# A change to a kernel

A Trainium2 kernel in raw Bass for eight cores. Each change is traced through the code before it is run; then its result is given, and at the end why.

## The inputs

The reference program's inputs, by name, type and shape, before any split over the cores:

~~~text
x: float32 [128, 64, 256]
fside_16xSxS_0: float32 [16, 64, 64]
cond_64: float32 [128, 64]
mask_BxS_bk0: bool [128, 64]
mask_BxS_bf1: bool [128, 64]
L0_cond_g_in: float32 [256]
L0_cond_null_attn_bias: float32 [16]
L0_cond_Wq: float32 [256, 1024]
L0_cond_Wkv: float32 [256, 128]
L0_cond_Wo: float32 [1024, 256]
L0_cond_g_out: float32 [256]
L1_cond_g_norm: float32 [256]
L1_cond_Wq: float32 [256, 1024]
L1_cond_Wkv: float32 [256, 128]
L1_cond_q_scale: float32 [64]
L1_cond_k_scale: float32 [64]
L1_cond_null_attn_bias: float32 [16]
L1_cond_w0: float32 [1, 256]
L1_cond_b0: float32 [256]
L1_cond_g0: float32 [256]
L1_cond_w1: float32 [256, 256]
L1_cond_b1: float32 [256]
L1_cond_g1: float32 [256]
L1_cond_w2: float32 [256, 16]
L1_cond_b2: float32 [16]
L1_cond_Wout: float32 [1024, 256]
L1_cond_g_out: float32 [256]
L2_cond_wt: float32 [8, 256]
L2_cond_wg: float32 [8, 64]
L2_cond_w_gate: float32 [8, 256, 128]
L2_cond_w_up: float32 [8, 256, 128]
L2_cond_w_down: float32 [8, 128, 256]
L2_cond_sw_gate: float32 [256, 256]
L2_cond_sw_up: float32 [256, 256]
L2_cond_sw_down: float32 [256, 256]
L3_cond_g_in: float32 [256]
L3_cond_null_attn_bias: float32 [16]
L3_cond_Wq: float32 [256, 1024]
L3_cond_Wkv: float32 [256, 128]
L3_cond_Wo: float32 [1024, 256]
L3_cond_g_out: float32 [256]
~~~

## The kernel

This version passes the check below. Parts that the changes do not touch are left out, as marked.

~~~python
from contextlib import ExitStack
import concourse.bass as bass
from concourse import mybir
CORES = 8
P = 128
D = 256
KC = D // P
S = 64
B_ALL = 128
B = B_ALL // CORES
DH = 64
H = 16
NP = H // 2
SEQ = P // S
TPG = 4
GW = TPG * P
NG = B * S // GW
NT = NG * TPG
HALF = H // 2
# ... lines 20 to 23 left out
NCH = E + SM // M
G64 = 64
NPOS = 2 * S
BIG = 1e30
# ... lines 28 to 34 left out
I32 = mybir.dt.int32
F32R = mybir.dt.float32r
BF16 = mybir.dt.bfloat16
U8 = mybir.dt.uint8
# ... lines 39 to 41 left out
ATTENTIONS = ["L0", "L1", "L3"]
UNITS = [(name, g) for name in ATTENTIONS for g in range(NG)]
MOE_AFTER = 2 * NG
MOE_TILES = MOE_AFTER * TPG
LAST_UNIT = len(UNITS) - 1
LAST_TILE = len(UNITS) * TPG - 1
# ... lines 48 to 54 left out
ITEMS = {"L0": ITEMS_PLAIN, "L1": ITEMS_COSINE, "L3": ITEMS_PLAIN}
def items_of(u):
    return [item for item in ITEMS[UNITS[u][0]] if not (u == MOE_AFTER and item[0] == "xT")]
STEPS_BEFORE = [sum(len(items_of(v)) for v in range(u)) for u in range(len(UNITS))]
def nth_item(u, kind, n):
    return STEPS_BEFORE[u] + items_of(u).index((kind, n))
# ... lines 61 to 68 left out
def after(u):
    return None if u in (MOE_AFTER - 1, LAST_UNIT) else u + 1
def spread(u):
    return after(u) is not None and UNITS[u + 1][0] == UNITS[u][0] and u in (0, MOE_AFTER)
def late(u):
    return after(u) is not None and not spread(u)
def follows_late(u):
    return before(u) is not None and late(u - 1)
# ... lines 77 to 81 left out
TAIL = [slice(0, 2), slice(2, 3), slice(3, 4)]
# ... lines 83 to 86 left out
def program(nc, a, out):
    ctx = ExitStack()
    with ctx:
        def sb(name, shape, dt=F32):
            return ctx.enter_context(nc.sbuf_tensor(name, shape, dt))
        def ps(name, shape, dt=F32):
            return ctx.enter_context(nc.psum_tensor(name, shape, dt))
        def sem(name):
            return ctx.enter_context(nc.semaphore(name))
        def split(name, shape):
            return [sb(f"{name}_{part}", shape, F32R) for part in ("high", "low")]
        X = sb("X", [P, NT, D])
        wq_landing = sb("wq_landing", [P, KC, H * DH])
        wkv_landing = sb("wkv_landing", [P, KC, 2 * DH])
        SMALL = dict(gout=D, gin=KC, nv_col=1, kv_col=1, nk=DH, ks=DH, qs=DH, bnull=H)
        def attention_set(which):
            w = dict(wo=sb(f"wo_{which}", [P, NP, D])[:, :, :], bias=sb(f"bias_{which}", [P, H, S])[:, :, :])
# ... lines 104 to 109 left out
        W = {"L0": early_w, "L1": late_w, "L3": late_w}
        wq_parts = split("wq", [P, KC, H * DH])
# ... lines 112 to 118 left out
        qT = sb("qT", [P, 2, NP, GW])
        kBD = sb("kBD", [P, 2, TPG, SEQ, 2, S])
        vBD = sb("vBD", [P, 2, TPG, SEQ, 2, DH])
        v_sb = sb("v_sb", [P, TPG, DH])
        xn = sb("xn", [P, TPG, D])
        kvT = xn[:, 0:2, :].rearrange("p t d -> p (t d)")
        kd = xn[:, 2:4, :].rearrange("p t (u r d) -> p (t u) r d", u=2, r=2)
        xT_parts = [split(f"xT_{par}", [P, KC, GW]) for par in ("even", "odd")]
# ... lines 127 to 135 stand in the diff
        stats = sb("stats", [P, 2 * TPG, 6])
        mv = sb("mv", [P, 2 * TPG, 2])
        rstd = sb("rstd", [P, 2 * TPG])
        shift_x = sb("shift_x", [P, TPG])
        rs_in = sb("rs_in", [P, TPG * H])
        rs_a = sb("rs_a", [P, TPG * H])
        rs_b = sb("rs_b", [P, TPG * H])
        qr = sb("qr", [P, 2, TPG, HALF])
# ... lines 144 to 148 left out
        lower = sb("lower", [P, E, E])
        cond_logits = sb("cond_logits", [P, NT, E])
        selE = sb("selE", [3 * E, E, P], BF16)
        w3T = [sb(f"w3T_{par}", [3 * E, GW], BF16)[:, :] for par in ("even", "odd")]
        compare = xn[:, 0:2, :].rearrange("p t (u e f) -> p t u e f", e=E, f=E)
        gt, ge = compare[:, 0], compare[:, 1]
        small = xn[:, 2:4, :].rearrange("p t d -> p (t d)")[:, 0:11 * TPG * E].rearrange("p (n t e) -> p n t e", t=TPG, e=E)
        lg, ex, score, rank, wgt, left = [small[:, n] for n in range(6)]
# ... lines 157 to 165 stand in the diff
            oT = attention("oT", [P, 2, NP, P])
        down_low = sb("down_low", [P, NCH, D], F32R)
        hid_parts = [[sb(f"hid_{part}_{n}", [P, GW], F32R)[:, :] for n in range(2)] for part in ("high", "low")]
        shared_parts = split("shared", [P, 2, KC, SM // M, M])
        down_high = sb("down_high", [P, NCH, D], F32R)
        w_gate = wq_landing[:, :, :].rearrange("p k (e m) -> p k e m", e=E)
        w_down = early_w["wo"]
# ... lines 173 to 179 left out
        down_parts, s_down_parts = [[part[:, chunks] for part in (down_high, down_low)] for chunks in (slice(0, E), slice(E, NCH))]
# ... lines 181 to 189 left out
        w2_sb = tmp[:, 1280:1280 + KC * H].rearrange("p (k n) -> p k n", k=KC)
# ... lines 191 to 197 left out
        b2_col = tmp[0:H, 1984:1985]
        null_col = tmp[0:H, 1985:1986]
        pos_i = tmp[:, 1986:1987]
        pos_f = tmp[:, 1987:1988]
        rel_sb = h_exp[0:H, 0:NPOS]
        row_w0, row_b0, row_g0, row_b1 = [sq[:, n // 2, (n % 2) * D:(n % 2 + 1) * D] for n in range(4)]
        rel_rows = late_w["bias"]
        scores_ps = ps("scores_ps", [P, H, S])
# ... lines 206 to 211 left out
        gate_ps = [scores_ps[:, n * 8:n * 8 + 8, :].rearrange("p h j -> p (h j)") for n in range(2)]
# ... lines 213 to 221 left out
        qss_ps = [spare_y[:, 0:TPG * HALF], pair_ps[:, 0, 0:TPG * HALF]]
        rel_dram = nc.dram_tensor("rel_dram", [H, NPOS], F32, kind="Internal").ap()
# ... lines 224 to 228 left out
        w_proj_landed = {n: sem(f"w_proj_landed_{n}") for n in ATTENTIONS}
        w_rest_landed = {n: sem(f"w_rest_landed_{n}") for n in ATTENTIONS}
        PROJ_LOADS = {"L0": 4 * 16, "L1": 7 * 16, "L3": 4 * 16}
        REST_LOADS = {"L0": 7 * 16, "L1": 5 * 16, "L3": 7 * 16}
# ... lines 233 to 238 left out
        mask_landed = sem("mask_landed")
# ... lines 240 to 264 left out
        xn_ready = sem("xn_ready")
        xn_shared = sem("xn_shared")
        xT_high = sem("xT_high")
        proj_done = sem("proj_done")
        proj_free = [sem(f"proj_free_{n}") for n in ("even", "odd")]
        kd_ready = sem("kd_ready")
        squared = sem("squared")
# ... lines 272 to 278 stand in the diff
        shifted = sem("shifted")
        exp_done = sem("exp_done")
        rc_ready = sem("rc_ready")
        pr_ready = sem("pr_ready")
        prT_done = sem("prT_done")
        prT_ready = sem("prT_ready")
        pv_done = sem("pv_done")
# ... lines 286 to 308 left out
        block = ctx.enter_context(nc.Block())
# ... lines 310 to 312 left out
        def _(sp):
            names = {"L0": dict(gin="L0_cond_g_in", wq="L0_cond_Wq", wkv="L0_cond_Wkv", wo="L0_cond_Wo",
                                gout="L0_cond_g_out", bnull="L0_cond_null_attn_bias"),
                     "L1": dict(gin="L1_cond_g_norm", wq="L1_cond_Wq", wkv="L1_cond_Wkv", wo="L1_cond_Wout",
# ... lines 317 to 319 left out
            def load_x(g):
                for half in range(2):
                    tiles = slice(half * TPG // 2, (half + 1) * TPG // 2)
                    sp.dma_start(group(g)[:, tiles, :], x_dram[g][:, tiles, :]).then_inc(x_landed[g][half], 16)
            def load_projections(name):
                w, s, n = W[name], names[name], w_proj_landed[name]
# ... lines 326 to 330 left out
                if name == "L1":
# ... lines 332 to 334 left out
            def load_rest(name):
                w, s, n = W[name], names[name], w_rest_landed[name]
                sp.dma_start(w["bnull"], rows(a[s["bnull"]], P, 0, 0, [[1, H]])).then_inc(n, 16)
                if name != "L1":
                    for half in range(SEQ):
                        sp.dma_start(w["bias"][half * S:half * S + S], a["fside_16xSxS_0"].rearrange("h i j -> i h j")
# ... lines 341 to 348 left out
            for dst, src in ((cond_sb, cond), (wt_sb, a["L2_cond_wt"]), (wg_sb, a["L2_cond_wg"])):
                sp.dma_start(dst, src).then_inc(router_landed, 16)
            for dst, src in ((row_w0, "w0"), (row_b0, "b0"), (row_g0, "g0"), (row_b1, "b1"), (row_g1, "g1")):
                sp.dma_start(dst, rows(a["L1_cond_" + src], P, 0, 0, [[1, D]])).then_inc(pos_landed, 16)
            sp.dma_start(w1_sb, a["L1_cond_w1"].rearrange("(k p) n -> p k n", p=P)).then_inc(pos_landed, 16)
            sp.dma_start(w2_sb, a["L1_cond_w2"].rearrange("(k p) n -> p k n", p=P)).then_inc(pos_landed, 16)
            for dst, src in ((b2_col, "b2"), (null_col, "null_attn_bias")):
# ... lines 356 to 365 stand in the diff
            sp.wait_ge(lgt_stored, 16)
            for half in range(SEQ):
                sp.dma_start(cond_logits[half * S:half * S + S],
                             bass.AP(lgt_dram.tensor, half * E, [[0, S], [SEQ * E, NT], [1, E]])).then_inc(lgt_landed, 16)
            sp.wait_ge(prep_ready, 1)
            load_projections("L1")
            sp.wait_ge(rel_ready, 1)
            sp.dma_start(rel_dram, rel_sb).then_inc(rel_stored, 16)
            sp.wait_ge(rel_stored, 16)
            for half in range(SEQ):
                sp.dma_start(rel_rows[half * S:half * S + S],
                             bass.AP(rel_dram.tensor, 0, [[1, S], [NPOS, H], [1, S]])).then_inc(rel_landed, 16)
            load_rest("L1")
# ... lines 379 to 405 left out
        def _(pe):
# ... lines 407 to 409 left out
            def keep_busy(bank, par, products):
                for _ in range(products):
                    nc.tensor.matmul(bank, ident[:, :], kBD[:, par, 0:2].rearrange("p t b h j -> p (t b h j)"), start=True, stop=True)
# ... lines 413 to 431 left out
            def pos_product(n):
                pe.wait_ge(pos_hT, n + 1)
                for k in range(KC):
# ... lines 435 to 437 left out
                    else:
                        last = nc.tensor.matmul(spare_y[0:H, 0:NPOS], w2_sb[:, k, :], hT_pos[:, k, :],
                                                start=(k == 0), stop=(k == KC - 1))
                last.then_inc(setup_pe, 1)
            def bias_rows(half):
                pe.wait_ge(const_ready, 2)
                pe.wait_ge(rel_landed, 16 * SEQ)
# ... lines 445 to 448 left out
                nc.tensor.matmul(proj_ps[:, :], reverse[:, :],
                                 rel_rows[:, half * HALF:(half + 1) * HALF, :].rearrange("p h j -> p (h j)"),
                                 start=True, stop=True).then_inc(setup_pe, 1)
            def item(u, kind, n):
                par, bank = u % 2, bank_of(u, kind, n)
# ... lines 454 to 460 left out
                elif kind == "kv":
                    pe.wait_ge(prep_kv_ready, ATTENTIONS.index(UNITS[u][0]) + 1)
# ... lines 463 to 466 left out
                elif kind == "q" and n == 0:
                    pe.wait_ge(prep_high, KC * 2 * (ATTENTIONS.index(UNITS[u][0]) + 1))
# ... lines 469 to 487 left out
                else:
# ... lines 489 to 493 left out
                    for i, (lhsT, rhs) in enumerate(steps):
# ... lines 495 to 497 left out
                        if kind == "q" and n == 0 and i == 2 * KC:
                            pe.wait_ge(prep_ready, ATTENTIONS.index(UNITS[u][0]) + 1)
                        last = nc.tensor.matmul(out_bank, lhsT, rhs, start=(i == 0), stop=(i == len(steps) - 1))
                last.then_inc(proj_done, 1)
            def query_sums(u, n):
# ... lines 503 to 509 left out
                for t in range(TPG):
                    at = t * HALF + 2 * n % HALF
                    last = nc.tensor.matmul(qss_ps[half][:, at:at + 2], sq[:, n % 2, t * P:(t + 1) * P], pair_ones[:, :],
                                            start=True, stop=True)
                last.then_inc(sq_used, 1)
            def scores(u, t, half):
                tile, par = u * TPG + t, u % 2
                if t == 0 and half == 0:
# ... lines 518 to 529 stand in the diff
                if tile:
                    pe.wait_ge(prT_ready, 2 * (tile - 1) + half + 1)
                for n in range(half * NP // 2, (half + 1) * NP // 2):
                    last = nc.tensor.transpose(prT_ps[:, n, :], pr[:, 2 * n:2 * n + 2, :].rearrange("p h j -> p (h j)"),
                                               ident[:, :])
                last.then_inc(prT_done, 1)
            def values(tile, b):
                u, t = divmod(tile, TPG)
# ... lines 538 to 545 left out
                nc.tensor.matmul(pv_ps, vBD[:, u % 2, t, b].rearrange("p h d -> p (h d)"), prT[:, :, b * S:(b + 1) * S],
                                 start=True, stop=True).then_inc(pv_done, 1)
            def out_projection(tile, part, parts=2):
                w = W[UNITS[tile // TPG][0]]
                if part == 0:
                    if tile < 3:
                        pe.wait_ge(*((pos_arg, 2), (pos_hT, 2), (rel_ready, 1))[tile])
                    if tile % (NG * TPG) == 0:
                        name = UNITS[tile // TPG][0]
# ... lines 555 to 564 left out
            def step(u, t):
                tile = u * TPG + t
                behind = t if before(u) is None else TPG
                first = t == 0 and follows_late(u)
                values_due = behind >= 2 and not first
# ... lines 570 to 576 left out
                if first:
# ... lines 578 to 596 left out
                if t == TPG - 1 and late(u):
# ... lines 598 to 603 left out
                    for b in range(SEQ):
# ... lines 605 to 626 left out
            def front(g, i):
                par, x, bank = g % 2, group(g) if g < NG else xn, front_bank(g, i)
# ... lines 629 to 641 left out
                elif i == 2:
                    steps = [(w[:, k, :], b[:, k, :]) for k in range(KC) for w, b in passes(wtT, xT_parts[par])]
# ... lines 644 to 654 left out
            def gate_up(g, c, products=range(2)):
                chunk, par = g * NCH + c, g % 2
# ... lines 657 to 667 left out
                if chunk < 2:
                    pe.wait_ge(scores_used, 2 * (MOE_TILES - 1) + c + 1)
                    pe.wait_ge(prT_ready, 2 * (MOE_TILES - 1) + c + 1)
                else:
                    pe.wait_ge(hid_ready, chunk - 1)
                for which in products:
                    bank, done = ((gate_ps[c % 2], gate_done), (up_ps[c % 2], up_done))[which]
                    steps = [(w[:, k, :], b[:, k, :]) for k in range(KC) for w, b in passes(weights[which], xT_parts[par])]
# ... lines 676 to 685 left out
            def down(g, c):
# ... lines 687 to 690 left out
                if chunk == 0:
                    pe.wait_ge(early_split, KC + 2)
                    pe.wait_ge(oT_ready, 2 * MOE_TILES)
                    pe.wait_ge(y_ready, MOE_TILES)
# ... lines 695 to 697 left out
                for t in range(TPG):
                    hidden = [part[c % 2][:, t * P:(t + 1) * P] for part in hid_parts]
                    steps = passes(hidden, weights)
                    for n, (lhsT, rhs) in enumerate(steps):
                        last = nc.tensor.matmul(down_ps[t // 2][:, t % 2, :], lhsT, rhs, start=(c == 0 and t % 2 == 0 and n == 0),
                                                stop=(c == NCH - 1 and n == len(steps) - 1), skip_group_check=True)
                last.then_inc(down_done, 1)
            def experts():
                end = MOE_TILES
# ... lines 707 to 714 left out
                for n in range(SEQ):
# ... lines 716 to 723 left out
                for g in range(NG):
                    for c in range(NCH):
# ... lines 726 to 738 left out
                        if c in FRONT_AT[1:] and g + 1 < NG:
                            front(g + 1, FRONT_AT.index(c))
                        if c in AFTER_AT and g == NG - 1:
                            front(NG, AFTER_AT.index(c))
# ... lines 743 to 761 left out
            for u in range(MOE_AFTER, len(UNITS)):
# ... lines 763 to 776 left out
        def _(sa):
# ... lines 778 to 780 left out
            def fill_bias(half):
                sa.wait_ge(setup_pe, 7 + half)
                heads = slice(half * HALF, (half + 1) * HALF)
                nc.scalar.activation(W["L1"]["bias"][:, heads, :].rearrange("p h j -> p (h j)"), proj_ps[:, :], ACT.Copy
                                     ).then_inc(bias_filled, 1)
            def prepare(name, kind, k):
                sa.wait_ge(w_proj_landed[name], PROJ_LOADS[name])
                if name == "L1":
# ... lines 789 to 794 left out
                nc.scalar.activation(parts[0][:, k, :], raw[:, k, :], ACT.Copy, scale=W[name]["gin"][:, k:k + 1]
# ... lines 796 to 804 left out
            def split_early_high(n):
# ... lines 806 to 808 left out
                else:
                    sa.wait_ge(w_down_landed, 16)
                    half = slice((n - KC) * E // 2, (n - KC + 1) * E // 2)
                    high, whole = down_parts[0][:, half], w_down[:, half]
                nc.scalar.activation(high, whole, ACT.Copy).then_inc(early_high, 1)
            def normalised_x(u, tiles=range(TPG)):
                sa.wait_ge(norm_ready, u + 1)
                if u:
                    kind = "kT" if UNITS[u - 1][0] == "L1" else "kvt"
                    sa.wait_ge(proj_done, nth_item(u - 1, kind, 0) + 1)
                for t in tiles:
                    ins = nc.scalar.activation(xn[:, t, :], X[:, (u % NG) * TPG + t, :], ACT.Identity,
                                                bias=shift_x[:, t:t + 1], scale=rstd[:, TPG + t:TPG + t + 1])
                    if t == shared_x(u).start - 1:
                        ins.then_inc(xn_ready, 1)
            def item(u, kind, n):
                name, par, bank = UNITS[u][0], u % 2, bank_of(u, kind, n)
                if kind == "kvt":
                    if name != "L1":
                        sa.wait_ge(proj_free[bank_of(u, "kv", 0)], nth_in_bank(u, "kv", 0) + 1)
                        src = kvT[0:DH, :].rearrange("p (t b j) -> p t b j", t=TPG, b=SEQ)
                        for h in range(2):
                            nc.scalar.activation(kBD[h * DH:(h + 1) * DH, par, :, :, h, :], src, ACT.Copy)
# ... lines 832 to 835 left out
                elif kind == "kv":
                    scale = 1.0 if name == "L1" else kscale[:, :]
                    sa.wait_ge(prep_kv_ready, ATTENTIONS.index(name) + 1)
                    sa.wait_ge(const_ready, 3)
                    nc.scalar.activation(kvT, proj_banks[bank], ACT.Identity, bias=W[name]["kv_col"], scale=scale
                                         ).then_inc(proj_free[bank], 1)
                elif kind == "kT":
                    src = proj_banks[bank].rearrange("p (t b j) -> p t b j", t=TPG, b=SEQ)
                    nc.scalar.activation(kBD[0:S, par, :, :, 0, :], src[0:S], ACT.Copy)
                    nc.scalar.activation(kBD[S:P, par, :, :, 1, :], src[S:P], ACT.Copy).then_inc(proj_free[bank], 1)
                else:
                    nc.scalar.activation(qT[:, par, n, :], proj_banks[bank], ACT.Copy).then_inc(proj_free[bank], 1)
# ... lines 848 to 852 left out
            def place_values(u):
# ... lines 854 to 856 left out
                for b in range(SEQ):
                    for r in range(2):
                        last = nc.scalar.activation(vBD[r * S:(r + 1) * S, u % 2, :, b, r, :], v_sb[b * S:(b + 1) * S], ACT.Copy)
                last.then_inc(v_ready, 1)
            def take_out(tile, b):
                name = UNITS[tile // TPG][0]
# ... lines 863 to 865 left out
                nc.scalar.activation(oT[:, tile % 2, :, b * S:(b + 1) * S], pv_ps, ACT.Identity, bias=W[name]["nv_col"]
# ... lines 867 to 873 left out
            def exponentials(tile, half):
                heads = slice(half * HALF, (half + 1) * HALF)
                sa.wait_ge(shifted, 2 * tile + half + 1)
                nc.scalar.activation(sc[:, heads, :], sc[:, heads, :], ACT.Exp).then_inc(exp_done, 1)
            def take_probs(tile, half):
                sa.wait_ge(prT_done, 2 * tile + half + 1)
                part = slice(half * NP // 2, (half + 1) * NP // 2)
                nc.scalar.activation(prT[:, part, :], prT_ps[:, part, :], ACT.Copy).then_inc(prT_ready, 1)
            def step(u, t):
                tile = u * TPG + t
                behind = t if before(u) is None else TPG
                first = t == 0 and follows_late(u)
                out_due = behind >= 2 and not first
# ... lines 887 to 901 left out
                if t == TPG - 1 and late(u):
# ... lines 903 to 907 left out
                    for b in range(SEQ):
# ... lines 909 to 911 left out
                elif first:
# ... lines 913 to 918 left out
                elif tile == MOE_TILES - 1:
# ... lines 920 to 939 left out
                if behind >= 2 and not first:
                    take_y(tile - 2)
            def unit(u):
                for t in range(TPG):
                    step(u, t)
                    if u == 1 and t == 0:
                        for k in range(KC):
                            prepare("L1", "kv", k)
                    if u == 1 and t % 2 == 0:
                        prepare("L1", "q", t // 2)
# ... lines 950 to 993 left out
            def experts():
                end = MOE_TILES
# ... lines 996 to 1003 left out
                for b in range(SEQ):
# ... lines 1005 to 1008 left out
                for g in range(NG):
                    for c in range(NCH):
# ... lines 1011 to 1015 left out
                        if g + 1 < NG:
                            if c in FRONT_AT:
                                front(g + 1, FRONT_AT.index(c))
# ... lines 1019 to 1026 left out
                        if g == NG - 1 and c in AFTER_AT:
                            front(NG, AFTER_AT.index(c))
# ... lines 1029 to 1040 left out
            for u in range(MOE_AFTER, len(UNITS)):
                unit(u)
            for b in range(SEQ):
# ... lines 1044 to 1046 left out
            for b in range(SEQ):
# ... lines 1048 to 1050 left out
        def _(pool):
            links = [0]
            def linked(ins):
                links[0] += 1
                ins.then_inc(pool_link, 1)
                pool.wait_ge(pool_link, links[0])
            def select(ap, pattern, base=0, op=ALU.not_equal, fill=1.0, per_partition=1):
                return nc.gpsimd.affine_select(out=ap, in_=ap, compare_op=op, fill=fill, base=base, pattern=pattern,
                                               channel_multiplier=per_partition)
            def constants():
                linked(nc.gpsimd.memset(ident[:, :], 0.0))
                select(ident[:, :], [[-1, P]]).then_inc(const_ready, 1)
# ... lines 1063 to 1065 left out
                for half in range(2):
                    part = slice(half * S, (half + 1) * S)
                    linked(select(reverse[part, part], [[1, S]], base=1 - S))
                nc.gpsimd.iota(pos_i.bitcast(I32), pattern=[[0, 1]], base=S - 1, channel_multiplier=-1).then_inc(const_ready, 1)
# ... lines 1070 to 1072 left out
                nc.gpsimd.memset(kBD[:, :, :, :, :, :].rearrange("p q t b r j -> p (q t b r j)"), 0.0)
                nc.gpsimd.memset(vBD[:, :, :, :, :, :].rearrange("p q t b r j -> p (q t b r j)"), 0.0).then_inc(const_ready, 1)
            def router_constants():
                linked(nc.gpsimd.memset(identb[:, :], 0.0))
                linked(select(identb[:, :], [[-1, P]]))
                linked(nc.gpsimd.memset(lower[:, :, :], 1.0))
                linked(select(lower[:, :, :], [[1, E], [-1, E]], op=ALU.is_gt, fill=0.0, per_partition=0))
                linked(nc.gpsimd.memset(selE[:, :, :], 0.0))
                for n in range(2):
                    linked(select(selE[:, :, :], [[-1, E], [0, P]], base=-n * E))
                select(selE[:, :, :], [[-1, E], [0, P]], base=-2 * E).then_inc(sel_ready, 1)
                pool.wait_ge(sel_ready, 1)
            def bias_less_null(name):
                pool.wait_ge(w_rest_landed[name], REST_LOADS[name])
                w = W[name]
# ... lines 1088 to 1109 stand in the diff
                nc.gpsimd.tensor_tensor(sc[:, heads, :], sc[:, heads, :], mx[:, heads].unsqueeze(2).to_broadcast([P, HALF, S + 1]),
                                        ALU.subtract).then_inc(shifted, 1)
            def normalise(tile, half):
                heads = slice(half * HALF, (half + 1) * HALF)
                pool.wait_ge(rc_ready, 2 * tile + half + 1)
                if tile:
                    pool.wait_ge(prT_done, 2 * (tile - 1) + half + 1)
                null_logits(heads)
                nc.gpsimd.tensor_tensor(pr[:, heads, :], sc[:, heads, 0:S], rc[:, heads].unsqueeze(2).to_broadcast([P, HALF, S]),
                                        ALU.mult).then_inc(pr_ready, 1)
# ... lines 1120 to 1150 stand in the diff
                        for n in range(KC):
                            split_early_low(n)
                    if u == MOE_AFTER - 1:
                        for n in range(KC, KC + 2):
                            split_early_low(n)
            def split_early_low(n):
                pool.wait_ge(early_high, n + 1)
                if n < KC:
                    (high, low), whole = [part[:, n] for part in up_parts], w_up[:, n]
                else:
                    pool.wait_ge(prT_done, 2 * MOE_TILES)
                    half = slice((n - KC) * E // 2, (n - KC + 1) * E // 2)
                    (high, low), whole = [part[:, half] for part in down_parts], w_down[:, half]
# ... lines 1164 to 1169 stand in the diff
        def _(ve):
            class Links:
                n = 0
                def add(self, ins):
                    ins.then_inc(link, 1)
                    self.n += 1
                def wait(self):
                    ve.wait_ge(link, self.n)
            own = Links()
            tt, ts, stt = nc.vector.tensor_tensor, nc.vector.tensor_scalar, nc.vector.scalar_tensor_tensor
            def linked(ins):
                own.add(ins)
                own.wait()
            def rsqrt(n, result, between=()):
                v, r, s = rs_in[:, 0:n], rs_a[:, 0:n], rs_b[:, 0:n]
                others = list(between)
                def then(ins):
                    own.add(ins)
                    if others:
                        others.pop(0)()
                    own.wait()
                then(ts(r.bitcast(I32), v.bitcast(I32), 1, None, ALU.logical_shift_right))
                then(ts(s.bitcast(I32), r.bitcast(I32), -1.0, RSQRT_MAGIC, ALU.mult, ALU.add))
                for step in range(3):
                    then(tt(r, s, s, ALU.mult))
                    then(stt(r, r, -0.5, v, ALU.mult, ALU.mult))
                    then(stt(s if step < 2 else result, r, 1.5, s, ALU.add, ALU.mult))
                for other in others:
                    other()
            def router_operands():
# ... lines 1200 to 1202 left out
                for part in wtT:
                    for k in range(KC):
                        last = ts(part[:, k, :], ident[:, :], 0.0, None, ALU.mult)
                linked(last)
                src = y_ps[:, 2 * P:2 * P + KC * E].rearrange("p (k e) -> p k e", k=KC)
                linked(nc.vector.tensor_copy(wtT[0][:, :, 0:E], src))
                tt(wtT[1][:, :, 0:E], src, wtT[0][:, :, 0:E].bitcast(F32), ALU.subtract).then_inc(router_ready, 1)
# ... lines 1210 to 1212 left out
            def pos_norm(n, between=()):
                if n == 0:
                    ve.wait_ge(const_ready, 2)
                    ve.wait_ge(pos_landed, 16 * 9)
                    linked(nc.vector.tensor_copy(pos_f, pos_i.bitcast(I32)))
                    linked(stt(h_pos, row_w0, pos_f, row_b0, ALU.mult, ALU.add))
                else:
                    ve.wait_ge(setup_pe, 4)
                    linked(tt(h_pos, spare_y[:, 0:D], row_b1, ALU.add))
                linked(nc.vector.bn_stats(stats[:, 0, :], h_pos))
                linked(nc.vector.bn_aggr(mv[:, 0, :], stats[:, 0, :]))
                linked(ts(rs_in[:, 0:1], mv[:, 0, 1:2], EPS, None, ALU.add))
                rsqrt(1, rstd[:, 0:1], between)
                own.wait()
                linked(ts(h_pos, h_pos, mv[:, 0, 0:1], rstd[:, 0:1], ALU.subtract, ALU.mult))
                tt(h_pos, h_pos, (row_g0, row_g1)[n], ALU.mult).then_inc(pos_arg, 1)
            def pos_silu(n):
                ve.wait_ge(pos_exp, n + 1)
                linked(ts(h_exp, h_exp, 1.0, None, ALU.add))
                linked(nc.vector.reciprocal(h_exp, h_exp))
                tt(h_pos, h_pos, h_exp, ALU.mult).then_inc(pos_h, 1)
# ... lines 1234 to 1236 left out
            def pos_bias():
                ve.wait_ge(setup_pe, 6)
                ts(rel_sb, spare_y[0:H, 0:NPOS], b2_col, null_col, ALU.add, ALU.subtract).then_inc(rel_ready, 1)
            def prepare(name, kind, k):
                w, layer = W[name], ATTENTIONS.index(name)
                ve.wait_ge(w_proj_landed[name], PROJ_LOADS[name])
                if kind == "kv" and k == 0:
                    ts(w["kv_col"][0:DH], w["kv_col"][0:DH], 0.0 if name == "L1" else -(DH ** -0.5), None, ALU.mult)
                    ts(w["kv_col"][DH:P], w["kv_col"][DH:P], -1.0, None, ALU.mult)
                raw, parts = projections[kind]
                ve.wait_ge(prep_high, KC * (2 * layer + (kind == "q")) + k + 1)
                ins = stt(parts[1][:, k, :], raw[:, k, :], w["gin"][:, k:k + 1], parts[0][:, k, :].bitcast(F32),
                          ALU.mult, ALU.subtract)
                if k == KC - 1:
                    ins.then_inc(prep_kv_ready if kind == "kv" else prep_ready, 1)
            def null_key(between):
                w = W["L1"]
                ve.wait_ge(w_proj_landed["L1"], PROJ_LOADS["L1"])
                square = ksb[:, 0, :]
                linked(tt(square, w["nk"], w["nk"], ALU.mult))
                linked(nc.vector.tensor_reduce(kss[:, 0:1], square, AX_X, ALU.add))
                linked(ts(rs_in[:, 0:1], kss[:, 0:1], TINY_SQ, None, ALU.max))
                rsqrt(1, krn[:, 0:1], between)
                own.wait()
                linked(stt(w["ks"], w["ks"], TEMPERATURE, w["qs"], ALU.mult, ALU.mult))
                linked(stt(w["nk"], w["nk"], krn[:, 0:1], w["ks"], ALU.mult, ALU.mult))
            def split_low(n):
                parts, whole = expert_weights[n]
                ve.wait_ge(moe_high, KC * (n + 1))
                for k in range(KC):
                    last = tt(parts[1][:, k], whole[:, k], parts[0][:, k].bitcast(F32), ALU.subtract)
# ... lines 1268 to 1283 left out
            def norm_x(u, between=()):
# ... lines 1285 to 1287 left out
                stt(shift_x[:, :], mv[:, TPG:2 * TPG, 0], -1.0, rstd[:, TPG:2 * TPG], ALU.mult, ALU.mult).then_inc(norm_ready, 1)
            def normalised_x(u):
                own.wait()
                if u:
                    ve.wait_ge(proj_done, nth_item(u - 1, "kT" if UNITS[u - 1][0] == "L1" else "kvt", 0) + 1)
                for t in shared_x(u):
                    last = ts(xn[:, t, :], tile_of_x(u, t), mv[:, TPG + t, 0:1], rstd[:, TPG + t:TPG + t + 1],
                              ALU.subtract, ALU.mult)
                last.then_inc(xn_shared, 1)
            def norms(first, n, between=()):
                own.wait()
                linked(ts(rs_in[:, 0:n], mv[:, first:first + n, 1], EPS, None, ALU.add))
                rsqrt(n, rstd[:, first:first + n], between)
                own.wait()
            def centred(u, t):
                stt(y_sb[:, u % 2, t, :], y_of(u, t), mv[:, t, 0:1], W[UNITS[u][0]]["gout"], ALU.subtract, ALU.mult)
            def y_of(u, t):
                return y_bank(LAST_TILE) if u * TPG + t == LAST_TILE else y_sb[:, u % 2, t, :]
            def y_stats(u, first, last, centre):
                name = UNITS[u][0]
                if u % NG == 0 and first == 0:
# ... lines 1309 to 1313 left out
                for t in range(first, last + 1):
                    ins = nc.vector.bn_stats(stats[:, t, :], y_of(u, t))
                linked(ins)
                for t in range(first, last + 1):
                    ins = nc.vector.bn_aggr(mv[:, t, :], stats[:, t, :])
                own.add(ins)
                if centre:
                    own.wait()
                    for t in range(first, last + 1):
                        centred(u, t)
            def add_y(u, tiles=range(TPG)):
                for t in tiles:
                    x = tile_of_x(u, t)
                    last = stt(x, y_sb[:, u % 2, t, :], rstd[:, t:t + 1], x, ALU.mult, ALU.add)
# ... lines 1328 to 1331 left out
            def low_xT(u, n):
                bank = bank_of(u, "xT", n)
                ve.wait_ge(xT_high, nth_xT(u, n) + 1)
                tt(xnT[1][:, n, :], proj_banks[bank], xnT[0][:, n, :].bitcast(F32), ALU.subtract).then_inc(proj_free[bank], 1)
            def take_kv(u):
                cosine, bank = UNITS[u][0] == "L1", bank_of(u, "kvt", 0)
# ... lines 1338 to 1341 left out
                if cosine:
                    own.add(nc.vector.tensor_copy(ksb[:, :, :], kv[:, :, 0:DH]))
                nc.vector.tensor_copy(v_sb[:, :, :], kv[:, :, DH:2 * DH]).then_inc(proj_free[bank], 1)
            def keys(u):
                w = W["L1"]
                own.wait()
                linked(tt(ksq, ksb[:, :, :], ksb[:, :, :], ALU.mult))
                linked(nc.vector.tensor_reduce(kss[:, :], ksq, AX_X, ALU.add))
                linked(ts(rs_in[:, 0:TPG], kss[:, :], TINY_SQ, None, ALU.max))
                rsqrt(TPG, krn[:, :])
                linked(tt(ksb[:, :, :], ksb[:, :, :], krn[:, :].unsqueeze(2).to_broadcast([P, TPG, DH]), ALU.mult))
                linked(tt(ksb[:, :, :], ksb[:, :, :], w["ks"].unsqueeze(1).to_broadcast([P, TPG, DH]), ALU.mult))
                for r in range(2):
                    last = tt(kd[:, :, r, :], ksb[:, :, :], w["nk"].unsqueeze(1).to_broadcast([P, TPG, DH]), ALU.subtract)
                last.then_inc(kd_ready, 1)
            def query_norms(u, half, between=()):
                ve.wait_ge(sq_used, u % NG * NP + (half + 1) * NP // 2)
                n = TPG * HALF
# ... lines 1360 to 1362 left out
                own.wait()
            def late_projections(u):
                take_kv(u)
                if UNITS[u][0] == "L1":
# ... lines 1367 to 1369 left out
            def in_turn(steps):
                for each in steps:
                    each()
                    own.wait()
            def score_max(tile, half):
                u, t = divmod(tile, TPG)
                heads = slice(half * HALF, (half + 1) * HALF)
                cosine = UNITS[u][0] == "L1"
                def scaled():
                    ve.wait_ge(scores_done, 2 * tile + half + 1)
                    if tile:
# ... lines 1381 to 1396 stand in the diff
                    nc.vector.tensor_reduce(mx[:, heads], sc[:, heads, :], AX_X, ALU.max).then_inc(max_ready, 1)
                return ((scaled,) if cosine else ()) + (biased, top)
            def sums(tile, half):
                heads = slice(half * HALF, (half + 1) * HALF)
                def total():
                    ve.wait_ge(exp_done, 2 * tile + half + 1)
                    own.add(nc.vector.tensor_reduce(den[:, heads], sc[:, heads, :], AX_X, ALU.add))
                def inverse():
                    nc.vector.reciprocal(rc[:, heads], den[:, heads]).then_inc(rc_ready, 1)
                return total, inverse
            def step(u, t):
# ... lines 1408 to 1415 left out
                if t == 2 and prev is not None:
# ... lines 1417 to 1419 left out
                elif t == 0 and UNITS[u][0] == "L1":
# ... lines 1421 to 1442 left out
                else:
                    if t == TPG - 1 and late(u):
                        if u == 1:
                            prepare("L1", "q", 1)
                        for n in range(KC):
                            low_xT(u + 1, n)
                    if tile == MOE_TILES - 1:
# ... lines 1450 to 1452 left out
                    if prev is not None and t < 2 and not (t == 0 and follows_late(u)):
                        y_stats(prev, (0, 2)[t], t + 1, True)
                    in_turn(sums(tile, 1))
                    if prev is not None and t == 2:
# ... lines 1457 to 1459 left out
            def unit(u):
                for t in range(TPG):
                    step(u, t)
                    if u == 1 and t == 0:
                        for k in range(KC):
                            prepare("L1", "kv", k)
                        prepare("L1", "q", 0)
                if late(u):
                    late_projections(u + 1)
            def front_low(g, n):
                ve.wait_ge(xT_high, KC * (MOE_AFTER + g) + n + 1)
                tt(xT_parts[g % 2][1][:, n, :], front_bank(g, n), xT_parts[g % 2][0][:, n, :].bitcast(F32), ALU.subtract
                   ).then_inc(front_free, 1)
            def route_logits(g):
                ve.wait_ge(front_done, g * FRONT + 4)
                if g == 0:
                    ve.wait_ge(lgt_landed, 16 * SEQ)
                tt(lg, proj_ps[:, :].rearrange("p (t n) -> p t n", t=TPG)[:, :, 0:E], cond_logits[:, g * TPG:(g + 1) * TPG, :],
                   ALU.add).then_inc(front_free, 1)
                ve.wait_ge(front_free, g * FRONT + 4)
                linked(nc.vector.tensor_reduce(lmax, lg, AX_X, ALU.max))
                tt(lg, lg, lmax.to_broadcast([P, TPG, E]), ALU.subtract).then_inc(lg_ready, 1)
            def rank_experts(g):
                ve.wait_ge(ex_ready, g + 1)
                linked(nc.vector.tensor_reduce(lsum, ex, AX_X, ALU.add))
                linked(nc.vector.reciprocal(lrec, lsum))
                linked(tt(score, ex, lrec.to_broadcast([P, TPG, E]), ALU.mult))
                mine = score.unsqueeze(3).to_broadcast([P, TPG, E, E])
                other = score.unsqueeze(2).to_broadcast([P, TPG, E, E])
                tt(gt, other, mine, ALU.is_gt)
                linked(tt(ge, other, mine, ALU.is_ge))
                linked(tt(ge, ge, gt, ALU.subtract))
                linked(tt(ge, ge, lower[:, :, :].unsqueeze(1).to_broadcast([P, TPG, E, E]), ALU.mult))
                linked(tt(gt, gt, ge, ALU.add))
                linked(nc.vector.tensor_reduce(rank, gt, AX_X, ALU.add))
            def route(g):
                linked(ts(rank, rank, 2.0, None, ALU.is_lt))
                linked(tt(wgt, rank, score, ALU.mult))
                linked(nc.vector.tensor_reduce(wsum, wgt, AX_X, ALU.add))
                linked(ts(wsum, wsum, 1e-20, None, ALU.add))
                linked(nc.vector.reciprocal(wrec, wsum))
                linked(tt(wgt, wgt, wrec.to_broadcast([P, TPG, E]), ALU.mult))
                linked(nc.vector.tensor_copy(w3[:, :, 0:E], wgt))
                linked(tt(left, wgt, w3[:, :, 0:E], ALU.subtract))
                linked(nc.vector.tensor_copy(w3[:, :, E:2 * E], left))
                linked(tt(left, left, w3[:, :, E:2 * E], ALU.subtract))
                nc.vector.tensor_copy(w3[:, :, 2 * E:3 * E], left).then_inc(w3_ready, 1)
            def hidden(g, c):
# ... lines 1508 to 1510 left out
                linked(tt(act[c % 2], gate_ps[c % 2], act[c % 2], ALU.max))
                ins = tt(hid[c % 2], act[c % 2], up_ps[c % 2], ALU.mult)
                if c < E:
                    linked(ins)
                    ve.wait_ge(wb_done, g * E + c + 1)
                    ins = tt(hid[c % 2], hid[c % 2], wb_ps, ALU.mult)
                ins.then_inc(hid_ready, 1)
            def hidden_low(g, c):
# ... lines 1519 to 1522 left out
                tt(hid_parts[1][c % 2], hid[c % 2], hid_parts[0][c % 2].bitcast(F32), ALU.subtract).then_inc(hid_split, 1)
            def add_to_x(g):
                ve.wait_ge(down_done, (g + 1) * NCH)
                for half in range(2):
                    tiles = slice(half * TPG // 2, (half + 1) * TPG // 2)
                    tt(group(g)[:, tiles, :], down_ps[half], group(g)[:, tiles, :], ALU.add).then_inc(moe_done, 1)
            def experts():
# ... lines 1530 to 1536 left out
                for g in range(NG):
                    for c in range(NCH):
# ... lines 1539 to 1550 left out
                        if g + 1 < NG:
                            if c in FRONT_AT[:KC]:
                                front_low(g + 1, FRONT_AT.index(c))
# ... lines 1554 to 1566 left out
                        if g == NG - 1 and c in AFTER_AT:
                            front_low(NG, AFTER_AT.index(c))
# ... lines 1569 to 1593 left out
            for u in range(MOE_AFTER, len(UNITS)):
                unit(u)
            for tiles in TAIL:
                first, n = tiles.start, tiles.stop - tiles.start
                y_stats(LAST_UNIT, first, first + n - 1, False)
                norms(first, n, tuple(lambda t=t: centred(LAST_UNIT, t) for t in range(first, first + n)))
                add_y(LAST_UNIT, range(first, first + n)).then_inc(tail_done, 1)
SPLIT = ("x", "cond_64", "mask_BxS_bk0", "mask_BxS_bf1")
def kernel(**inputs):
# ... lines 1603 to 1608 left out
    cores = []
# ... lines 1610 to 1614 left out
    aps = {name[len("in_"):]: nc.dram_tensor(name, v.shape, mybir.dt.from_np(v.dtype), kind="ExternalInput").ap()
           for name, v in cores[0].items()}
    out = nc.dram_tensor("out", (B, S, D), F32, kind="ExternalOutput").ap()
# ... lines 1618 to 1620 left out
~~~

## The check

Each version is built for the chip and then run in the instruction-level simulator with its race detector on. The run must end, and the outputs must be finite and agree with the reference within bounds. A version can fail by a data race, a semaphore race, a deadlock, NaN or inf, wrong values, a read of memory that it has not written, or a refusal by the build. The simulator fills memory that was never written with NaN and refuses most reads of bytes that still belong to an earlier tile.

## Change 1, to the kernel above

~~~diff
--- before.py
+++ after.py
@@ -127,9 +127,9 @@
         xnT = xT_parts[0]
         y_sb = sb("y_sb", [P, 2, TPG, D])
         sq = sb("sq", [P, 2, GW])
-        mask_words = {kind: sb(f"mask_words_{kind}", [P, NT, S // 4], I32) for kind in ("bk0", "bf1")}
+        mask_words = {kind: sb(f"mask_words_{kind}", [SEQ, NT, S // 4], I32) for kind in ("bk0", "bf1")}
         mask_of = {"L0": "bk0", "L1": "bf1", "L3": "bk0"}
-        mk = sb("mk", [P, S])
+        seq_rows = sb("seq_rows", [SEQ, SEQ, S], BF16)
         mx = sb("mx", [P, H])
         den = sb("den", [P, H])
         rc = sb("rc", [P, H])
@@ -157,9 +157,9 @@
         lmax, lsum, lrec, wsum, wrec = [small[:, n, :, 0:1] for n in range(6, 11)]
         w3 = sb("w3", [P, TPG, 3 * E], BF16)[:, :, :]
         with ExitStack() as attention_only:
-            def attention(name, shape):
-                return attention_only.enter_context(nc.sbuf_tensor(name, shape, F32))
-            bm = attention("bm", [P, H, S])
+            def attention(name, shape, dt=F32):
+                return attention_only.enter_context(nc.sbuf_tensor(name, shape, dt))
+            mask_rows = {kind: attention(f"mask_rows_{kind}", [SEQ, NT, S], BF16) for kind in ("bk0", "bf1")}
             sc = attention("sc", [P, H, S + 1])
             pr = attention("pr", [P, H, S])
             prT = attention("prT", [P, NP, P])
@@ -272,7 +272,8 @@
         sq_used = sem("sq_used")
         qss_read = sem("qss_read")
         v_ready = sem("v_ready")
-        bm_ready = sem("bm_ready")
+        mask_ready = sem("mask_ready")
+        bias_ready = sem("bias_ready")
         scores_done = sem("scores_done")
         scores_used = sem("scores_used")
         max_ready = sem("max_ready")
@@ -356,10 +357,8 @@
                 sp.dma_start(dst, a["L1_cond_" + src].rearrange("(h o) -> h o", o=1)).then_inc(pos_landed, 16)
             load_x(1)
             for kind in ("bk0", "bf1"):
-                src = a["mask_BxS_" + kind].rearrange("(t b) j -> b t j", b=SEQ)
-                for half in range(SEQ):
-                    sp.dma_start(mask_words[kind][half * S:half * S + S],
-                                 src[half:half + 1].to_broadcast([S, NT, S // 4])).then_inc(mask_landed, 16)
+                sp.dma_start(mask_words[kind][:, :, :], a["mask_BxS_" + kind].rearrange("(t b) j -> b t j", b=SEQ)
+                             ).then_inc(mask_landed, 16)
             load_rest("L0")
             sp.wait_ge(logits_ready, 1)
             sp.dma_start(lgt_dram, logits_sb).then_inc(lgt_stored, 16)
@@ -518,12 +517,18 @@
                     pe.wait_ge(proj_free[bank_of(u, "q", NP - 1)], nth_in_bank(u, "q", NP - 1) + 1)
                 if tile:
                     pe.wait_ge(scores_used, 2 * (tile - 1) + half + 1)
+                if tile in (0, MOE_TILES) and half == 0:
+                    pe.wait_ge(mask_ready, 1 + tile // MOE_TILES)
+                name, g = UNITS[u]
+                nc.tensor.matmul(scores_ps[:, half * HALF:(half + 1) * HALF, :], seq_rows[:, :, :].rearrange("p b i -> p (b i)"),
+                                 mask_rows[mask_of[name]][:, g * TPG + t, :].unsqueeze(1).to_broadcast([SEQ, HALF, S]),
+                                 start=True, stop=False, skip_group_check=True)
                 for n in range(half * NP // 2, (half + 1) * NP // 2):
                     for b in range(SEQ):
                         last = nc.tensor.matmul(
                             scores_ps[b * S:(b + 1) * S, 2 * n:2 * n + 2, :].rearrange("p h j -> p (h j)"),
                             qT[:, par, n, t * P + b * S:t * P + (b + 1) * S],
-                            kBD[:, par, t, b].rearrange("p h j -> p (h j)"), start=True, stop=True)
+                            kBD[:, par, t, b].rearrange("p h j -> p (h j)"), start=False, stop=True, skip_group_check=True)
                 last.then_inc(scores_done, 1)
             def probs_transposed(tile, half):
                 pe.wait_ge(pr_ready, 2 * tile + half + 1)
@@ -1088,22 +1093,18 @@
                 linked(nc.gpsimd.tensor_tensor(w["bias"], w["bias"], w["bnull"].unsqueeze(2).to_broadcast([P, H, S]),
                                                ALU.subtract))
             def bias_causal(name, half):
-                linked(select(W[name]["bias"][half * S:(half + 1) * S], [[0, H], [-1, S]], op=ALU.is_ge, fill=-BIG))
-            def mask(tile):
-                name, g = UNITS[tile // TPG]
-                if tile == 0:
-                    pool.wait_ge(mask_landed, 16 * 2 * SEQ)
-                words = mask_words[mask_of[name]][:, g * TPG + tile % TPG, :]
-                linked(nc.gpsimd.tensor_scalar(mk[:, :], words.bitcast(U8), BIG, -BIG, ALU.mult, ALU.add))
-            def mask_and_bias(tile, half):
-                heads = slice(half * HALF, (half + 1) * HALF)
-                bias = W[UNITS[tile // TPG][0]]["bias"]
-                if tile:
-                    pool.wait_ge(max_ready, 2 * (tile - 1) + half + 1)
-                nc.gpsimd.tensor_tensor(bm[:, heads, :], bias[:, heads, :], mk[:, :].unsqueeze(1).to_broadcast([P, HALF, S]),
-                                        ALU.add).then_inc(bm_ready, 1)
+                return select(W[name]["bias"][half * S:(half + 1) * S], [[0, H], [-1, S]], op=ALU.is_ge, fill=-BIG)
+            def sequence_rows():
+                linked(nc.gpsimd.memset(seq_rows[:, :, :], 0.0))
+                linked(select(seq_rows[:, :, :], [[-1, SEQ], [0, S]]))
+            def masks(kinds):
+                pool.wait_ge(mask_landed, 16 * 2)
+                for kind in kinds:
+                    last = nc.gpsimd.tensor_scalar(mask_rows[kind][:, :, :], mask_words[kind][:, :, :].bitcast(U8), BIG, -BIG,
+                                                   ALU.mult, ALU.add)
+                last.then_inc(mask_ready, 1)
             def null_logits(heads):
-                nc.gpsimd.memset(sc[:, heads, S:S + 1], 0.0)
+                return nc.gpsimd.memset(sc[:, heads, S:S + 1], 0.0)
             def shift(tile, half):
                 heads = slice(half * HALF, (half + 1) * HALF)
                 pool.wait_ge(max_ready, 2 * tile + half + 1)
@@ -1120,31 +1121,24 @@
             def unit(u):
                 for t in range(TPG):
                     tile = u * TPG + t
-                    more = t < TPG - 1 or after(u) is not None
                     for half in range(2):
                         shift(tile, half)
-                    if more:
-                        mask(tile + 1)
                     for half in range(2):
                         normalise(tile, half)
-                        if more:
-                            mask_and_bias(tile + 1, half)
                     if tile == FILL_TILE + 1:
                         pool.wait_ge(bias_filled, 2)
                         pool.wait_ge(pr_ready, 2 * tile + 2)
-                        for half in range(SEQ):
-                            bias_causal("L1", half)
+                        linked(bias_causal("L1", 0))
+                        bias_causal("L1", 1).then_inc(bias_ready, 1)
+                        pool.wait_ge(bias_ready, 2)
             def chain(name, units):
                 bias_less_null(name)
                 for half in range(SEQ):
-                    bias_causal(name, half)
-                first = units[0] * TPG
-                mask(first)
-                if first:
+                    linked(bias_causal(name, half))
+                if units[0]:
                     pool.wait_ge(down_done, NG * NCH)
-                null_logits(slice(0, H))
-                for half in range(2):
-                    mask_and_bias(first, half)
+                    masks(("bk0",))
+                null_logits(slice(0, H)).then_inc(bias_ready, 1)
                 for u in units:
                     unit(u)
                     if u == MOE_AFTER - 2:
@@ -1164,6 +1158,8 @@
                 nc.gpsimd.tensor_tensor(low, whole, high.bitcast(F32), ALU.subtract).then_inc(early_split, 1)
             constants()
             router_constants()
+            sequence_rows()
+            masks(("bk0", "bf1"))
             chain("L0", range(MOE_AFTER))
             chain("L3", range(MOE_AFTER, len(UNITS)))
         @block.vector
@@ -1381,16 +1377,19 @@
                         ve.wait_ge(pr_ready, 2 * (tile - 1) + half + 1)
                     tt(sc[:, heads, 0:S], scores_ps[:, heads, :], qr[:, half, t, :].unsqueeze(2).to_broadcast([P, HALF, S]),
                        ALU.mult).then_inc(scores_used, 1)
+                name = UNITS[u][0]
+                bias = W[name]["bias"]
                 def biased():
-                    ve.wait_ge(bm_ready, 2 * tile + half + 1)
+                    if tile % (NG * TPG) == 0 and half == 0:
+                        ve.wait_ge(bias_ready, ATTENTIONS.index(name) + 1)
                     if cosine:
                         ve.wait_ge(scores_used, 2 * tile + half + 1)
-                        own.add(tt(sc[:, heads, 0:S], sc[:, heads, 0:S], bm[:, heads, :], ALU.add))
+                        own.add(tt(sc[:, heads, 0:S], sc[:, heads, 0:S], bias[:, heads, :], ALU.add))
                         return
                     ve.wait_ge(scores_done, 2 * tile + half + 1)
                     if tile:
                         ve.wait_ge(pr_ready, 2 * (tile - 1) + half + 1)
-                    tt(sc[:, heads, 0:S], scores_ps[:, heads, :], bm[:, heads, :], ALU.add).then_inc(scores_used, 1)
+                    tt(sc[:, heads, 0:S], scores_ps[:, heads, :], bias[:, heads, :], ALU.add).then_inc(scores_used, 1)
                 def top():
                     if not cosine:
                         ve.wait_ge(scores_used, 2 * tile + half + 1)
~~~

### Trace

1. The hunks in order.
- Buffers: `mask_words` becomes [2, 8, 16] I32 on two partitions. `mk` becomes `seq_rows` [2, 2, 64] BF16.
- Attention arena: `bm` gives way to two `mask_rows` [2, 8, 64] BF16, so `sc`, `pr`, `prT` and `oT` move down.
- Semaphores: `bm_ready` goes; `mask_ready` and `bias_ready` come.
- SP: two mask DMAs instead of four.
- PE `scores`: one mask product opens each half bank, and the score products accumulate onto it.
- Pool: `mask` and `mask_and_bias` go; `sequence_rows` and `masks` come; `bias_causal` returns its instruction.
- DVE `biased`: adds `W[name]["bias"]` directly.

2. Constants. B = 16, GW = 512, NG = 2, NT = 8, TPG = 4. Six units, MOE_AFTER = 4, MOE_TILES = 16.

3. Is the mask value right? `seq_rows` starts at 0. `select` with pattern [[-1,2],[0,64]] and multiplier 1 tests p - b != 0 and fills 1.0 where p = b. Output partition b*64+i therefore receives mask_rows[b, t, :]. The source view "(t b) j -> b t j" puts sequence 2t+b on partition b. U8 value 1 gives BIG - BIG = 0, and 0 gives -1e30, finite in BF16. The other row contributes 0 * -1e30 = 0. The values match the old mask.

4. Are shapes and operands legal? lhsT is [2,128] BF16, rhs [2,8,64] BF16 with a zero-step head dimension, and out [128,8,64] fp32 = 512 columns. That is one 2 KiB bank: half 0 is the first bank, half 1 the second. Both operands start at partition 0. Pool touches SBUF only. DVE reads one PSUM input and one SBUF input in L0/L3, and two SBUF inputs starting at partition 0 in L1.

5. Does accumulation hold? The Trainium skill's PSUM page says that `first_mm` clears the bits over the bank and the quadrants written, and that later products without it add where bits are set. The mask product writes 128 partitions x 512 columns with `start=True`, so every bit is set. The sixteen-quarter layout that follows (n = 0..3, b = 0..1, 128 columns on 64 partitions, `start=False`) adds once to each element. No second `start=True` falls in that bank between them. TensorE products complete in order. The wait on `scores_used` 2*(tile-1)+half+1 precedes the mask product, so the previous reader is clear.

6. L1 now scales the mask: `scores_ps * qr`. Could -1e30 * qr misbehave? qr is an inverse query norm, positive and of ordinary size, so the product stays hugely negative and finite. Column S holds the null logit 0, so the row maximum stays finite even for a fully masked row. exp gives 0. An unmasked entry adds exactly 0. Values hold.

7. `mask_landed`: two DMAs of 16, and the wait is 32. The full count means both have landed. SP prints no wait on Pool before these DMAs, so `masks` before `chain("L0")` does not block.

8. `mask_ready`: first call makes 1, the L3 call makes 2. PE waits 1 + 0 = 1 at tile 0 and 1 + 16//16 = 2 at tile 16. The increment sits on the second `tensor_scalar` (bf1), with bk0 before it on the same queue and partitions, served by the same Q7 core in FIFO order.
Can PE at tile 16 wait in a circle? Pool waits `down_done` 2*NCH, then calls `masks(("bk0",))`. PE must have issued its last `down` before scores(16, 0). The last lines of PE `experts()` are left out; the visible order puts the unit loop after it. No cycle is printed.

9. `bias_ready`: `null_logits(...)` in chain L0 gives 1, the second L1 `bias_causal` gives 2, chain L3 gives 3. DVE waits index+1 = 1, 2, 3 at tiles 0, 8, 16, half 0. Both L0 selects are linked before the first increment, and the first L1 select is linked before the second. Could the second increment meet the first wait? Pool's `shift(0)` needs `max_ready`, which DVE gives only after passing bias_ready 1. The third follows `down_done`, after DVE's tile 8. Each level is ordered.

10. What did `bm_ready` also protect? It put Pool's `null_logits` and normalise of the previous tile before DVE's next write of `sc`. `biased` and `scaled` still wait `pr_ready` 2*(tile-1)+half+1; tile 0 is covered by bias_ready 1. At tile 16 the old wait also kept DVE off `sc` until the arena was free. bias_ready 3 comes after Pool's `down_done` wait, so that closes too. `max_ready` is still waited on in `shift`.

11. Bias has a new reader, DVE, at the tile itself instead of Pool one tile ahead. SP's reload of `late_w["bias"]` for L3 stands behind left-out waits. They did not name `bm_ready`, since no hunk edits them. `load_rest("L3")` also overwrites L1's output weights, whose reader at tile 15 lies downstream of DVE's bias read. An ordering through that is expected, though not printed.

12. The arena. `bm` took 4096 B; now 2 x 1024 B. New offsets: masks 0–2048, sc 2048–6208, pr 6208–10304, prT 10304–14400, oT 14400–22592; each later tensor is 2048 B lower. If NCH is 10, down_low is 0–10240, the `hid` parts 10240–18432, shared 18432–26624, and down_high lies beyond the arena.
- Does `split_early_low` overwrite live masks? It waits `prT_done` 32. PE's mask product of tile 15 was issued before those transposes and finished in order. pr is done with by the same wait.
- hid high 0 used to lie over pr and now lies over prT; hid low 0 moved from prT to oT of even tiles. Tile 15's values product reads prT, and out_projection(14) reads oT. On ACT, the `for b in range(SEQ)` block stands before the chunk loop, and its lines are left out. If it holds the tile 15 `take_out`, its wait on the values product covers prT. The even oT reader is an earlier projection. This remains a possible race, not a shown one.
- In L3 the mask rewrite of bytes 0–1024 comes after `down_done`, so down_low is read out.

13. Space falls in the attention arena, and elsewhere bytes per partition are equal (256 B for 256 B). One semaphore is added net.

14. Weighing. No fault is met in the printed lines. The residual risks are the 2048 B shift under the expert overlays and the unseen SP wait before the bias reloads; either would be a data race. The riskiest new access is PE's read of `mask_rows` at tile 16, closed by `pe.wait_ge(mask_ready, 1 + tile // MOE_TILES)` together with Pool's `down_done` wait. The forecast is a pass.

Verdict before the run: it passes the check (chance of passing: 73 in 100).

### Result

The version passed the check. It also gave the right result on a Trainium2 chip.

## Why change 1 passed

A near version failed with a data race:

~~~text
RaceCondition: Serialization hazard (Pool instruction with Q7 core 4 reading SBUF partitions 64-79 then Pool instruction with Q7 core 0 reading SBUF partitions 64-79): the earlier instruction is Pool instruction #76 and engine Pool is only synchronized with Pool instructions through #72 when the current instruction issues; two Q7 cores both reading, or both writing, the same 16 SBUF partitions at the same time can corrupt data and hang the Pool engine (seen on trn2 hardware). Make the Pool engine wait for the earlier instruction's completion before it issues the current one.
Earlier instruction:
[cut]
~~~

From that version to this one:

~~~diff
--- before.py
+++ after.py
@@ -1094,6 +1094,5 @@
                                                ALU.subtract))
             def bias_causal(name, half):
-                ins = select(W[name]["bias"][half * S:(half + 1) * S], [[0, H], [-1, S]], op=ALU.is_ge, fill=-BIG)
-                linked(ins)
+                return select(W[name]["bias"][half * S:(half + 1) * S], [[0, H], [-1, S]], op=ALU.is_ge, fill=-BIG)
             def sequence_rows():
                 linked(nc.gpsimd.memset(seq_rows[:, :, :], 0.0))
@@ -1129,11 +1128,12 @@
                     if tile == FILL_TILE + 1:
                         pool.wait_ge(bias_filled, 2)
-                        for half in range(SEQ):
-                            last = select(W["L1"]["bias"][half * S:(half + 1) * S], [[0, H], [-1, S]], op=ALU.is_ge, fill=-BIG)
-                        last.then_inc(bias_ready, 1)
+                        pool.wait_ge(pr_ready, 2 * tile + 2)
+                        linked(bias_causal("L1", 0))
+                        bias_causal("L1", 1).then_inc(bias_ready, 1)
+                        pool.wait_ge(bias_ready, 2)
             def chain(name, units):
                 bias_less_null(name)
                 for half in range(SEQ):
-                    bias_causal(name, half)
+                    linked(bias_causal(name, half))
                 if units[0]:
                     pool.wait_ge(down_done, NG * NCH)
~~~

The fragile place is the causal fill of the L1 bias in Pool's `unit`. `bias_causal("L1", 1)` starts at partition 64, so its core 0 reads partitions 64–79. The full-width `normalise` products just before it read those partitions with core 4. By the message, two cores both reading, or both writing, the same 16 partitions at once can corrupt data and hang Pool, and a wait for completion separates them. The Trainium skill's GPSIMD page agrees that consecutive Pool instructions are no barrier between cores.

The near version waited only for `bias_filled`, then issued bare selects. Its message names core 4 then core 0 on 64–79, with #76 outstanding and synchronisation only through #72. #72 is likely the second `shift`, #76 the second `normalise` product, and the current instruction the half-1 select; the text that would name the pair is cut.

Here `pool.wait_ge(pr_ready, 2 * tile + 2)` waits for both products, which carry the `pr_ready` increments. `linked(...)` completes the first select. `pool.wait_ge(bias_ready, 2)` completes the second before the next full-width `shift`; what removing that wait alone would do was not run. The kernel before the change had the same `pr_ready` wait, and its `bias_causal` was itself linked.

The trace in hindsight. The forecast was right, but no step tests the hazard that the near version hit. Step 9 notes that the first L1 select is linked, only for counting `bias_ready`; the kept `pr_ready` wait and the new Pool wait on `bias_ready` go unexamined.

Step 5 is false in "sixteen-quarter layout": n = 0..3 and b = 0..1 give eight products per half.

Steps 3, 5 and 6 carry the value argument. Steps 11 and 12 leaned on left-out lines, and "If NCH is 10" was a guess. The simulator reported no race in the bias reloads or the shifted overlays, and the chip's result was right.

To carry over. When a change reworks Pool instructions that start at a partition other than 0, list the Pool instructions before and after them, map each one's cores from its own start partition, and find a completion wait wherever different cores meet on the same 16 partitions.
